# A change to a kernel

A Trainium2 kernel in Tile for eight cores. Each change is traced through the code before it is run; then its result is given, and at the end why.

## The inputs

From the reference program:

~~~python
kernel_name = 'mk_xattn_ffn_d1_seqx_r8_6848a2'
~~~

The reference program's inputs, by name, type and shape, before any split over the cores:

~~~text
x: bfloat16 [4, 256, 256]
ctx_1024: bfloat16 [4, 256, 128]
L0_xattn_in_proj_w: bfloat16 [256, 128]
L0_xattn_conv_w: bfloat16 [256, 4]
L0_xattn_conv_b: bfloat16 [256]
L0_xattn_x_proj_w: bfloat16 [40, 256]
L0_xattn_dt_proj_w: bfloat16 [256, 8]
L0_xattn_dt_proj_b: bfloat16 [256]
L0_xattn_A_log: bfloat16 [256, 16]
L0_xattn_D: bfloat16 [256]
L0_ffn_w_gate: bfloat16 [256, 8]
L0_ffn_w1: bfloat16 [8, 256, 512]
L0_ffn_w3: bfloat16 [8, 256, 512]
L0_ffn_w2: bfloat16 [8, 512, 256]
~~~

## The kernel

This version passes the check below.

~~~python
from contextlib import ExitStack
import concourse.bass as bass
import concourse.tile as tile
from concourse import mybir
from concourse.replica_groups import get_cc_xor_peer_info
F32 = mybir.dt.float32
BF16 = mybir.dt.bfloat16
ACT = mybir.ActivationFunctionType
ALU = mybir.AluOpType
GROUPS = [list(range(8))]
def input_shard_spec():
    ab = ("core_a", "core_b")
    return {
        "x": (ab, "hbm", None),
        "ctx_1024": (ab, None, None),
        "L0_xattn_dt_proj_w": ("hbm", None),
        "L0_xattn_dt_proj_b": ("hbm",),
        "L0_xattn_A_log": ("hbm", None),
        "L0_xattn_D": ("hbm",),
    }
BDVE = (0, 1)
WARM = (1, 1, 1, 2, 2, 2, 2, 0)
def kernel(tc: tile.TileContext, ins: dict, outs: list) -> None:
    nc = tc.nc
    eng = mybir.EngineType
    with (
        tc.sbuf_pool(name="const", bufs=1) as cp,
        tc.sbuf_pool(name="work", bufs=4) as wp,
        tc.manual_schedule(engines={eng.PE, eng.Activation, eng.DVE, eng.Pool, eng.SP}),
    ):
        with ExitStack() as ctx:
            _body(ctx, tc, nc, ins, outs[0], cp, wp)
def _body(ctx, tc, nc, ins, out, cp, wp):
    ctx_sb = cp.tile([128, 2, 128], BF16, name="ctx_sb")
    win_sb = cp.tile([128, 2, 128], BF16, name="win_sb")
    cw_sb = cp.tile([128, 2, 4], BF16, name="cw_sb")
    cb_sb = cp.tile([128, 2], BF16, name="cb_sb")
    xpw_sb = cp.tile([40, 256], BF16, name="xpw_sb")
    dtw_sb = cp.tile([128, 8], BF16, name="dtw_sb")
    dtb_sb = cp.tile([128, 1], BF16, name="dtb_sb")
    alog_sb = cp.tile([128, 16], BF16, name="alog_sb")
    d_sb = cp.tile([128, 1], BF16, name="d_sb")
    x_sb = cp.tile([128, 256], BF16, name="x_sb")
    wg_sb = cp.tile([128, 2, 8], BF16, name="wg_sb")
    w1_sb = cp.tile([128, 8, 2, 512], BF16, name="w1_sb")
    w3_sb = cp.tile([128, 8, 2, 512], BF16, name="w3_sb")
    w2_sb = cp.tile([128, 8, 4, 256], BF16, name="w2_sb")
    nc.sync.dma_start(out=cw_sb[:], in_=ins["L0_xattn_conv_w"].rearrange("(c p) k -> p c k", p=128))
    nc.sync.dma_start(out=win_sb[:], in_=ins["L0_xattn_in_proj_w"].rearrange("(c p) d -> p c d", p=128))
    nc.sync.dma_start(out=ctx_sb[:], in_=ins["ctx_1024"][0].rearrange("(c p) d -> p c d", p=128))
    nc.sync.dma_start(out=xpw_sb[:], in_=ins["L0_xattn_x_proj_w"][:])
    nc.sync.dma_start(out=dtw_sb[:], in_=ins["L0_xattn_dt_proj_w"][:])
    nc.sync.dma_start(out=x_sb[:], in_=ins["x"][0])
    nc.sync.dma_start(out=cb_sb[:], in_=ins["L0_xattn_conv_b"].rearrange("(c p) -> p c", p=128))
    ident = cp.tile([128, 128], BF16, name="ident")
    nc.gpsimd.memset(ident[:], 0.0)
    nc.gpsimd.affine_select(out=ident[:], in_=ident[:], compare_op=ALU.not_equal, fill=1.0, base=0,
                            pattern=[[-1, 128]], channel_multiplier=1)
    nident = cp.tile([128, 128], BF16, name="nident")
    nc.gpsimd.memset(nident[:], 0.0)
    nc.gpsimd.affine_select(out=nident[:], in_=nident[:], compare_op=ALU.not_equal, fill=-1.0, base=0,
                            pattern=[[-1, 128]], channel_multiplier=1)
    nc.sync.dma_start(out=alog_sb[:], in_=ins["L0_xattn_A_log"][:])
    nc.sync.dma_start(out=dtb_sb[:], in_=ins["L0_xattn_dt_proj_b"].rearrange("(p o) -> p o", o=1))
    nc.sync.dma_start(out=d_sb[:], in_=ins["L0_xattn_D"].rearrange("(p o) -> p o", o=1))
    nc.sync.dma_start(out=wg_sb[:], in_=ins["L0_ffn_w_gate"].rearrange("(k p) e -> p k e", p=128))
    for e in range(8):
        nc.sync.dma_start(out=w1_sb[:, e], in_=ins["L0_ffn_w1"][e].rearrange("(k p) i -> p k i", p=128))
        nc.sync.dma_start(out=w3_sb[:, e], in_=ins["L0_ffn_w3"][e].rearrange("(k p) i -> p k i", p=128))
        nc.sync.dma_start(out=w2_sb[:, e], in_=ins["L0_ffn_w2"][e].rearrange("(k p) i -> p k i", p=128))
    slide = cp.tile([128, 248], BF16, name="slide")
    zz = cp.tile([128, 240], BF16, name="zz")
    nc.vector.memset(zz[:], 0.0)
    nc.vector.memset(slide[:], 0.0)
    mhalf = cp.tile([128, 1], F32, name="mhalf")
    nc.vector.memset(mhalf[:], -0.5)
    eps = cp.tile([128, 1], F32, name="eps")
    nc.vector.memset(eps[:], 1e-5)
    hT = cp.tile([128, 260], BF16, name="hT")
    nc.vector.memset(hT[:, 0:4], 0.0)
    dA_bufs = []
    for i in range(4):
        t = cp.tile([128, 2, 256], F32, name=f"dA{i}")
        nc.vector.memset(t[:, :, 0:1], 0.0)
        dA_bufs.append(t)
    gsel = cp.tile([128, 16], BF16, name="gsel")
    e8m = cp.tile([128, 8], BF16, name="e8m")
    cwf = cp.tile([128, 2, 4], F32, name="cwf")
    recv_x = cp.tile([128, 128], BF16, name="recv_x")
    recv_o = [cp.tile([128, n, 256], BF16, name=f"recv_o{i}") for i, n in enumerate((3, 4))]
    for t in recv_o:
        nc.vector.memset(t[:], 0.0)
    scr = cp.tile([128, 1], F32, name="scr")
    nc.scalar.activation(scr[:], mhalf[:], ACT.Silu)
    sel = cp.tile([128, 16, 16, 8], BF16, name="sel")
    nc.gpsimd.tensor_copy(sel[:], nident[:].rearrange("p (g k) -> p g k", k=8).unsqueeze(2).to_broadcast([128, 16, 16, 8]))
    st0 = cp.tile([128, 6], F32, name="st0")
    mv0 = cp.tile([128, 2], F32, name="mv0")
    rs0 = cp.tile([128, 1], F32, name="rs0")
    ve0 = cp.tile([128, 1], F32, name="ve0")
    nb0 = cp.tile([128, 1], F32, name="nb0")
    sz = cp.tile([128, 256], BF16, name="sz")
    wk = cp.tile([128, 2, 4, 128], BF16, name="wk")
    dg = cp.tile([128, 2, 4, 128], BF16, name="dg")
    u = cp.tile([128, 2, 256], BF16, name="u")
    uo = cp.tile([128, 256], BF16, name="uo")
    xpT = cp.tile([128, 2, 40], BF16, name="xpT")
    dtT = cp.tile([8, 128], BF16, name="dtT")
    m_sb = cp.tile([128, 2, 128], BF16, name="m_sb")
    bw = cp.tile([128, 2, 2, 128], BF16, name="bw")
    am = cp.tile([128, 16, 8], BF16, name="am")
    arep = cp.tile([128, 16], F32, name="arep")
    dd = cp.tile([128, 128], BF16, name="dd")
    dd2 = cp.tile([128, 2, 256], BF16, name="dd2")
    bc = cp.tile([128, 2, 256], BF16, name="bc")
    pt = ctx.enter_context(tc.psum_pool(name="pt", bufs=2))
    def small(shape, dtype, name):
        return pt.tile(shape, dtype, name=name, tag="small")
    with tc.psum_pool(name="pro", bufs=1) as pp:
        ht_ps = pp.tile([128, 512], BF16, name="ht_ps")
        wk0_ps = [pp.tile([128, 256], F32, name=f"wk0_ps{i}") for i in range(2)]
        wk1_ps = pp.tile([128, 512], F32, name="wk1_ps")
        xc_ps = [pp.tile([128, 256], F32, name=f"xc_ps{c}") for c in range(2)]
        hT_ps, tp_ps = ht_ps[:, 0:256], ht_ps[:, 256:512]
        warm_ps = small([128, 512], F32, "warm_ps")
        def warm(n, cols):
            for _ in range(n):
                nc.tensor.matmul(warm_ps[:, 0:cols], lhsT=zz[:, 0:128], rhs=zz[:, 0:cols], start=True, stop=True)
        warm(11, 240)
        warm(3, 64)
        mv_ps = small([128, 2, 256], F32, "mv_ps")
        v_ps = mv_ps[:, 1, :]
        with nc.allow_low_precision(reason="0/1 selector"):
            nc.vector.tensor_reduce(out=slide[:, 120:128], in_=ident[:].rearrange("p (n k) -> p k n", k=8),
                                    axis=mybir.AxisListType.X, op=ALU.add)
            nc.vector.tensor_reduce(out=gsel[:], in_=ident[:].rearrange("p (g k) -> p g k", k=8),
                                    axis=mybir.AxisListType.X, op=ALU.add)
        nc.vector.tensor_copy(e8m[:], slide[:, 120:128])
        for c in range(2):
            nc.vector.tensor_tensor(out=dg[:, c], in0=ident[:].unsqueeze(1).to_broadcast([128, 4, 128]),
                                    in1=cw_sb[:, c, :].unsqueeze(2).to_broadcast([128, 4, 128]), op=ALU.mult)
        for i in range(2):
            nc.tensor.matmul(wk0_ps[i][:], lhsT=win_sb[:, 0, :], rhs=dg[:, 0, 2 * i:2 * i + 2].rearrange("p k e -> p (k e)"), start=True, stop=True)
        for c in range(2):
            nc.tensor.transpose(ht_ps[:, c * 128:(c + 1) * 128], ctx_sb[:, c, :], ident[:])
        nc.scalar.copy(wk[:, 0, 0:2].rearrange("p k e -> p (k e)"), wk0_ps[0][:])
        nc.vector.tensor_copy(wk[:, 0, 2:4].rearrange("p k e -> p (k e)"), wk0_ps[1][:])
        nc.scalar.copy(hT[:, 3:259], hT_ps)
        nc.tensor.matmul(wk1_ps[:], lhsT=win_sb[:, 1, :], rhs=dg[:, 1].rearrange("p k e -> p (k e)"), start=True, stop=True)
        nc.tensor.transpose(ht_ps[0:8, 384:512], dtw_sb[:], ident[:])
        nc.scalar.copy(dtT[:], ht_ps[0:8, 384:512])
        nc.vector.tensor_copy(wk[:, 1].rearrange("p k e -> p (k e)"), wk1_ps[:])
        nc.vector.bn_stats(out=st0[:], in_=x_sb[:])
        nc.vector.bn_aggr(out=mv0[:], in_=st0[:])
        nc.vector.tensor_scalar(out=ve0[:], in0=mv0[:, 1:2], scalar1=1e-5, scalar2=None, op0=ALU.add)
        nc.gpsimd.tensor_tensor(out=rs0[:], in0=ve0[:], in1=mhalf[:], op=ALU.pow)
        pid = nc.vector.partition_id()
        half = nc.vector.snap(pid % 2)
        other = nc.vector.snap(1 - half)
        for c in range(2):
            for k in range(4):
                nc.tensor.matmul(xc_ps[c][:], lhsT=wk[:, c, k, :], rhs=hT[:, k:k + 256], start=(k == 0), stop=(k == 3))
            nc.scalar.activation(u[:, c, :], xc_ps[c][:], ACT.Silu, bias=cb_sb[:, c:c + 1])
        for i in range(2):
            nc.tensor.matmul(mv_ps[:, 0, i * 128:(i + 1) * 128], lhsT=xpw_sb[0:8, i * 128:(i + 1) * 128], rhs=dtT[:], start=True, stop=True)
        nc.vector.tensor_copy(m_sb[:].rearrange("p c e -> p (c e)"), mv_ps[:, 0, :])
        for c in range(2):
            nc.tensor.transpose(ht_ps[:, 256 + c * 40:256 + (c + 1) * 40], xpw_sb[:, c * 128:(c + 1) * 128], ident[0:40, 0:40])
        nc.vector.tensor_copy(xpT[:].rearrange("p c k -> p (c k)"), tp_ps[:, 0:80])
        for c in range(2):
            nc.vector.tensor_scalar(out=bw[:, c, 0].rearrange("p (n k) -> p n k", k=8),
                                    in0=xpT[:, c, 8:24].unsqueeze(2).to_broadcast([128, 16, 8]), scalar1=-1.0, scalar2=None, op0=ALU.mult)
            nc.vector.tensor_copy(bw[:, c, 1].rearrange("p (n k) -> p n k", k=8),
                                  xpT[:, c, 24:40].unsqueeze(2).to_broadcast([128, 16, 8]))
        for c in range(2):
            nc.tensor.matmul(v_ps, lhsT=m_sb[:, c, :], rhs=u[:, c, :], start=(c == 0), stop=(c == 1))
        nc.vector.tensor_copy(uo[:], u[:, bass.ds(half, 1), :])
        nc.scalar.activation(dd2[:, 0, :], v_ps, ACT.Softplus, bias=dtb_sb[:])
        bc_ps = small([128, 2, 256], F32, "bc_ps")
        for t in range(2):
            for c in range(2):
                nc.tensor.matmul(bc_ps[:, t, :], lhsT=bw[:, c, t, :], rhs=u[:, c, :], start=(c == 0), stop=(c == 1))
        nc.vector.tensor_tensor(out=am[:], in0=alog_sb[:].unsqueeze(2).to_broadcast([128, 16, 8]),
                                in1=e8m[:].unsqueeze(1).to_broadcast([128, 16, 8]), op=ALU.mult)
        nc.vector.tensor_copy(bc[:], bc_ps[:])
        a_ps = small([128, 16], F32, "a_ps")
        nc.tensor.matmul(a_ps[:], lhsT=am[:].rearrange("p n k -> p (n k)"), rhs=gsel[:], start=True, stop=True)
        nc.vector.tensor_tensor(out=dd2[:, 1, :], in0=dd2[:, 0, :], in1=uo[:], op=ALU.mult)
        nc.scalar.activation(arep[:], a_ps[:], ACT.Exp)
    with tc.psum_pool(name="pbig", bufs=3) as pbig:
        y_ps = small([128, 256], F32, "y_ps")
        reps, cs_t, pend, done_y = {}, {}, [], 0
        def emit_rep(q):
            reps[q] = [pbig.tile([128, 2, 256], F32, name=f"rep{t}") for t in range(2)]
            for t in range(2):
                for i in range(2):
                    nc.tensor.matmul(reps[q][t][:, i, :], lhsT=sel[:, 2 * q + i].rearrange("p n k -> p (n k)"),
                                     rhs=dd2[:, t, :], start=True, stop=True)
        def emit_y(q):
            for i in range(2):
                g = 2 * q + i
                nc.tensor.matmul(y_ps[:], lhsT=slide[:, 120 - 8 * g:248 - 8 * g], rhs=cs_t[q][:, i, :],
                                 start=False, stop=(g == 15))
        def emit_cmul(q, e, gs=(0, 2)):
            if q not in cs_t:
                cs_t[q] = wp.tile([128, 2, 256], BF16, name="cs", bufs=8)
            n = gs[1] - gs[0]
            e.tensor_tensor(out=cs_t[q][:, gs[0]:gs[1], :], in0=s_ts[q][:, gs[0]:gs[1], :],
                            in1=bc[:, 1, :].unsqueeze(1).to_broadcast([128, n, 256]), op=ALU.mult)
        def warm(n, cols):
            for _ in range(n):
                nc.tensor.matmul(warm_ps[:, 0:cols], lhsT=ident[:], rhs=w1_sb[:, 0, 0, 0:cols], start=True, stop=True)
        emit_rep(0)
        emit_rep(1)
        emit_rep(2)
        du_t, b_ts, s_ts = {}, {}, {}
        def emit_du(q):
            du_t[q] = wp.tile([128, 2, 256], BF16, name="du")
            nc.scalar.copy(du_t[q][:], reps[q][1][:])
        def emit_dA(q):
            for i in range(2):
                g = 2 * q + i
                nc.scalar.activation(dA_bufs[q % 4][:, i, 1:256], reps[q][0][:, i, 1:256], ACT.Exp, scale=arep[:, g:g + 1])
        def emit_b(q):
            b_ts[q] = wp.tile([128, 2, 256], BF16, name="b_t")
            (nc.vector if q in BDVE else nc.gpsimd).tensor_tensor(
                out=b_ts[q][:], in0=reps[q][1][:] if q in BDVE else du_t[q][:], in1=bc[:, 0, :].unsqueeze(1).to_broadcast([128, 2, 256]), op=ALU.mult)
        def emit_scan(q):
            s_ts[q] = wp.tile([128, 2, 256], BF16, name="s", bufs=8)
            nc.vector.tensor_tensor_scan(out=s_ts[q][:].rearrange("p g l -> p (g l)"),
                                         data0=dA_bufs[q % 4][:].rearrange("p g l -> p (g l)"),
                                         data1=b_ts[q][:].rearrange("p g l -> p (g l)"), initial=0.0, op0=ALU.mult, op1=ALU.add)
        emit_b(0)
        emit_b(1)
        emit_dA(0)
        emit_dA(1)
        emit_du(2)
        emit_rep(3)
        emit_du(3)
        warm_ps = small([128, 512], F32, "warm_ps")
        pool_order = {0: (2, 3), 1: (4,), 2: (5,), 3: (6, "C1"), 4: (7, "C2"), 5: ("C3",)}
        dve_c = {1: (0,), 4: (4,), 5: (5,), 6: (6,), 7: (7,)}
        y_order = {2: (0,), 4: (1,), 5: (4,), 6: (2, 5), 7: (3,)}
        for q in range(8):
            if q == 1:
                nc.vector.tensor_tensor(out=dd[:], in0=ident[:], in1=d_sb[:].to_broadcast([128, 128]), op=ALU.mult)
                xp = cp.tile([128, 2, 128], BF16, name="xp")
                for i, h in ((0, half), (1, other)):
                    nc.vector.tensor_copy(xp[:, i, :], x_sb[:, bass.ds(h * 128, 128)])
                nc.vector.tensor_scalar(out=nb0[:], in0=mv0[:, 0:1], scalar1=rs0[:], scalar2=-1.0, op0=ALU.mult, op1=ALU.mult)
                nc.tensor.matmul(y_ps[:], lhsT=dd[:], rhs=uo[:], start=True, stop=False)
            emit_scan(q)
            for it in pool_order.get(q, ()):
                if isinstance(it, str):
                    emit_cmul(int(it[1]), nc.gpsimd, (0, 1) if it == "C3" else (0, 2))
                else:
                    if it not in du_t:
                        if it not in reps:
                            emit_rep(it)
                        emit_du(it)
                    emit_b(it)
            if q + 2 < 8:
                if q + 2 not in reps:
                    emit_rep(q + 2)
                emit_dA(q + 2)
            for p in dve_c.get(q, ()):
                emit_cmul(p, nc.vector)
            if q == 6:
                emit_cmul(3, nc.vector, (1, 2))
            if WARM[q]:
                warm(WARM[q], 512)
            for p in y_order.get(q, ()):
                emit_y(p)
        nc.scalar.activation(sz[:], x_sb[:], ACT.Silu, bias=nb0[:], scale=rs0[:])
        emit_y(6)
        emit_y(7)
    bk = ctx.enter_context(tc.psum_pool(name="bk", bufs=6))
    def bank(shape, name):
        return bk.tile(shape, F32, name=name, tag="bank")
    g_own = cp.tile([128, 128], BF16, name="g_own")
    g_oth = cp.tile([128, 128], BF16, name="g_oth")
    nc.vector.tensor_tensor(out=g_oth[:], in0=y_ps[:, bass.ds(other * 128, 128)], in1=sz[:, bass.ds(other * 128, 128)], op=ALU.mult)
    nc.vector.tensor_tensor(out=g_own[:], in0=y_ps[:, bass.ds(half * 128, 128)], in1=sz[:, bass.ds(half * 128, 128)], op=ALU.mult)
    res = [cp.tile([128, 128], BF16, name=f"res{i}") for i in range(2)]
    with tc.collective(replica_groups=GROUPS, shared_outs=[recv_x[:], recv_o[0][:], recv_o[1][:]], sems=3) as cc:
        sx, *so = cc.sems
        for arm in tc.SwitchCoreId([mybir.EngineType.Pool], n=128):
            peer = get_cc_xor_peer_info(arm.logical, 1)
            cc.remote_dma(recv_x[:], g_oth[:], remote_sem=sx, pid=peer.peer_pid, routing_id=peer.peer_routing_id, dma_engine_mask=peer.peer_dma_mask)
            cc.wait_inc(sx, bin(peer.peer_dma_mask).count("1"), acquire=[recv_x[:]])
        st1 = cp.tile([128, 2, 6], F32, name="st1")
        mv1 = cp.tile([128, 2], F32, name="mv1")
        rs1 = cp.tile([128, 1], F32, name="rs1")
        x2_ps = small([128, 2, 128], F32, "x2_ps")
        warm_ps = bank([128, 512], "warm_ps")
        def warm(n, cols):
            for _ in range(n):
                nc.tensor.matmul(warm_ps[:, 0:cols], lhsT=ident[:], rhs=w1_sb[:, 0, 0, 0:cols], start=True, stop=True)
        nc.tensor.matmul(x2_ps[:, 0, :], lhsT=ident[:], rhs=xp[:, 0, :], start=True, stop=False)
        nc.tensor.matmul(x2_ps[:, 0, :], lhsT=g_own[:], rhs=ident[:], start=False, stop=True)
        nc.vector.bn_stats(out=st1[:, 0, :], in_=x2_ps[:, 0, :])
        nc.tensor.matmul(x2_ps[:, 1, :], lhsT=ident[:], rhs=xp[:, 1, :], start=True, stop=False)
        warm(3, 128)
        nc.tensor.matmul(x2_ps[:, 1, :], lhsT=recv_x[:], rhs=ident[:], start=False, stop=True)
        nc.vector.bn_stats(out=st1[:, 1, :], in_=x2_ps[:, 1, :])
        nc.vector.bn_aggr(out=mv1[:], in_=st1[:])
        nc.scalar.activation(rs1[:], mv1[:, 1:2], ACT.Abs_reciprocal_sqrt, bias=eps[:])
        scr2 = cp.tile([128, 1], F32, name="scr2")
        nc.scalar.activation(scr2[:], mhalf[:], ACT.Silu)
        xn = cp.tile([128, 256], BF16, name="xn")
        nc.vector.tensor_scalar(out=xn[:], in0=x2_ps[:].rearrange("p i e -> p (i e)"), scalar1=mv1[:, 0:1], scalar2=rs1[:], op0=ALU.subtract, op1=ALU.mult)
        warm(12, 128)
        xt_ps = small([128, 2, 128], BF16, "xt_ps")
        xT = cp.tile([128, 2, 128], BF16, name="xT")
        for k in range(2):
            nc.tensor.transpose(xt_ps[:, k, :], xn[:, k * 128:(k + 1) * 128], ident[:])
        warm(4, 128)
        nc.vector.tensor_copy(xT[:, bass.ds(half, 1), :], xt_ps[:, 0, :].unsqueeze(1))
        nc.vector.tensor_copy(xT[:, bass.ds(other, 1), :], xt_ps[:, 1, :].unsqueeze(1))
        x2 = cp.tile([128, 256], F32, name="x2")
        for i, h in ((0, half), (1, other)):
            nc.vector.tensor_copy(x2[:, bass.ds(h * 128, 128)], x2_ps[:, i, :])
        a_t, b_t, hh_t = {}, {}, {}
        acc = [None, None]
        def up(e, js=(0, 1, 2, 3)):
            n = len(js) * 128
            a_t[e, js] = bank([128, n], "a")
            b_t[e, js] = bank([128, n], "b")
            for t, w in ((a_t, w1_sb), (b_t, w3_sb)):
                for i, j in enumerate(js):
                    for k in range(2):
                        nc.tensor.matmul(t[e, js][:, i * 128:(i + 1) * 128], lhsT=w[:, e, k, j * 128:(j + 1) * 128],
                                         rhs=xT[:, k, :], start=(k == 0), stop=(k == 1))
        def act(e, js=(0, 1, 2, 3)):
            n = len(js) * 128
            sa = wp.tile([128, n], BF16, name=f"sa{n}")
            nc.scalar.activation(sa[:], a_t[e, js][:], ACT.Silu)
            hh = cp.tile([128, n], BF16, name=f"hh{e}_{js[0]}")
            nc.vector.tensor_tensor(out=hh[:], in0=b_t[e, js][:], in1=sa[:], op=ALU.mult)
            for i, j in enumerate(js):
                hh_t[e, j] = hh[:, i * 128:(i + 1) * 128]
        def down(e, h, pool=small):
            cols = slice(h * 128, (h + 1) * 128)
            o_ps = bank([128, 128], "o") if pool is bank else small([128, 128], F32, "o_ps")
            for j in range(4):
                nc.tensor.matmul(o_ps[:], lhsT=hh_t[e, j], rhs=w2_sb[:, e, j, cols], start=(j == 0), stop=(j == 3))
            src = x2[:, cols] if e == 0 else acc[h][:]
            acc[h] = res[h] if e == 7 else wp.tile([128, 128], F32, name=f"acc{h}")
            nc.vector.scalar_tensor_tensor(out=acc[h][:], in0=o_ps[:], scalar=wt[:, e:e + 1], in1=src, op0=ALU.mult, op1=ALU.add)
        lg_ps = small([128, 8], F32, "lg_ps")
        for k in range(2):
            nc.tensor.matmul(lg_ps[:], lhsT=xT[:, k, :], rhs=wg_sb[:, k, :], start=(k == 0), stop=(k == 1))
        th = cp.tile([128, 8], F32, name="th")
        nc.scalar.activation(th[:], lg_ps[:], ACT.Tanh, scale=1.0 / 30.0)
        up(0)
        m8 = cp.tile([128, 8], F32, name="m8")
        nc.vector.max(out=m8[:], in_=th[:])
        nm = cp.tile([128, 1], F32, name="nm")
        nc.vector.tensor_scalar(out=nm[:], in0=m8[:, 0:1], scalar1=-15.0, scalar2=None, op0=ALU.mult)
        t2 = cp.tile([128, 8], F32, name="t2")
        nc.scalar.activation(t2[:], th[:], ACT.Tanh, scale=15.0, bias=nm[:])
        act(0)
        den = cp.tile([128, 8], F32, name="den")
        nc.vector.tensor_scalar(out=den[:], in0=t2[:], scalar1=-1.0, scalar2=1.0, op0=ALU.mult, op1=ALU.add)
        nc.vector.reciprocal(out=den[:], in_=den[:])
        pr = cp.tile([128, 8], F32, name="pr")
        psum_ = cp.tile([128, 1], F32, name="psum_")
        nc.vector.scalar_tensor_tensor(out=pr[:], in0=t2[:], scalar=1.0, in1=den[:], op0=ALU.add, op1=ALU.mult, accum_out=psum_[:])
        rp = cp.tile([128, 1], F32, name="rp")
        nc.vector.reciprocal(out=rp[:], in_=psum_[:])
        mk = cp.tile([128, 8], F32, name="mk")
        nc.vector.tensor_scalar(out=mk[:], in0=th[:], scalar1=m8[:, 1:2], scalar2=rp[:], op0=ALU.is_ge, op1=ALU.mult)
        wt = cp.tile([128, 8], F32, name="wt")
        nc.vector.tensor_tensor(out=wt[:], in0=mk[:], in1=pr[:], op=ALU.mult)
        up(1)
        act(1)
        up(2)
        for e in range(2, 7):
            act(e)
            down(e - 2, 0)
            down(e - 2, 1)
            if e < 6:
                up(e + 1)
        up(7, (0, 1))
        up(7, (2, 3))
        act(7, (0, 1))
        down(5, 0)
        down(5, 1)
        act(7, (2, 3))
        down(6, 0, bank)
        down(6, 1, bank)
        down(7, 0)
        down(7, 1, bank)
        for arm in tc.SwitchCoreId([mybir.EngineType.Pool], n=128):
            r = arm.logical % 8
            base = arm.logical - r
            if r:
                to = get_cc_xor_peer_info(arm.logical, r)
                far = int(r >= 4)
                for h in range(2):
                    cc.remote_dma(recv_o[far][:, r - (4 if far else 1), h * 128:(h + 1) * 128], res[h][:], remote_sem=so[far],
                                  pid=to.peer_pid, routing_id=to.peer_routing_id, dma_engine_mask=to.peer_dma_mask)
            else:
                for far, ranks in enumerate((range(1, 4), range(4, 8))):
                    total = sum(bin(get_cc_xor_peer_info(base + i, i).peer_dma_mask).count("1") for i in ranks)
                    cc.wait_inc(so[far], 2 * total, acquire=[recv_o[far][:]])
    ov = out.rearrange("b (h p) d -> p (b h) d", p=128)
    nc.sync.dma_start(out=ov[:, 1:4, :], in_=recv_o[0][:])
    nc.sync.dma_start(out=ov[:, 4:8, :], in_=recv_o[1][:])
    for h in range(2):
        nc.scalar.dma_start(out=ov[:, 0, h * 128:(h + 1) * 128], in_=res[h][:])
~~~

## The check

Each version is built for the chip and then run in the instruction-level simulator with its race detector on. The run must end, and the outputs must be finite and agree with the reference within bounds. A version can fail by a data race, a semaphore race, a deadlock, NaN or inf, wrong values, a read of memory that it has not written, or a refusal by the build. The simulator fills memory that was never written with NaN and refuses most reads of bytes that still belong to an earlier tile. Tile gives a tile its slot at its first write; tiles of one tag take their slots in the order in which the code first writes them, while other ready work may be reordered; a deadlock over slots is found when the kernel is built. The race detector takes semaphore waits and drains, with what follows from them, as order. Queue order serves between TensorE's matmuls and transposes, except in the row-tile case below; on another engine it does not order a compute instruction's write after an earlier compute instruction's read, whatever the distance. It also counts as data races, when nothing orders them, two engines on one PSUM bank and 32-partition quadrant, reads included; two matmuls from different row tiles of one tiling mode into one bank and quadrant; and two Pool instructions in which different Q7 cores both read or both write the same 16 partitions, the cores being counted from each operand's start partition. A wait on an engine's compute instruction covers its earlier compute instructions. Most reads of SBUF or PSUM bytes last written under another tensor's name are refused, padding included.

## Change 1, to the kernel above

~~~diff
--- before.py
+++ after.py
@@ -19,6 +19,7 @@
         "L0_xattn_D": ("hbm",),
     }
 BDVE = (0, 1)
+WPRO = (4, 4)
 WARM = (1, 1, 1, 2, 2, 2, 2, 0)
 def kernel(tc: tile.TileContext, ins: dict, outs: list) -> None:
     nc = tc.nc
@@ -88,8 +89,9 @@
     cwf = cp.tile([128, 2, 4], F32, name="cwf")
     recv_x = cp.tile([128, 128], BF16, name="recv_x")
     recv_o = [cp.tile([128, n, 256], BF16, name=f"recv_o{i}") for i, n in enumerate((3, 4))]
-    for t in recv_o:
-        nc.vector.memset(t[:], 0.0)
+    pid = nc.vector.partition_id()
+    half = nc.vector.snap(pid % 2)
+    other = nc.vector.snap(1 - half)
     scr = cp.tile([128, 1], F32, name="scr")
     nc.scalar.activation(scr[:], mhalf[:], ACT.Silu)
     sel = cp.tile([128, 16, 16, 8], BF16, name="sel")
@@ -123,9 +125,9 @@
         xc_ps = [pp.tile([128, 256], F32, name=f"xc_ps{c}") for c in range(2)]
         hT_ps, tp_ps = ht_ps[:, 0:256], ht_ps[:, 256:512]
         warm_ps = small([128, 512], F32, "warm_ps")
-        def warm(n, cols):
+        def warm(n, cols, dst=None):
             for _ in range(n):
-                nc.tensor.matmul(warm_ps[:, 0:cols], lhsT=zz[:, 0:128], rhs=zz[:, 0:cols], start=True, stop=True)
+                nc.tensor.matmul((dst or warm_ps)[:, 0:cols], lhsT=zz[:, 0:128], rhs=zz[:, 0:cols], start=True, stop=True)
         warm(11, 240)
         warm(3, 64)
         mv_ps = small([128, 2, 256], F32, "mv_ps")
@@ -154,9 +156,8 @@
         nc.vector.bn_aggr(out=mv0[:], in_=st0[:])
         nc.vector.tensor_scalar(out=ve0[:], in0=mv0[:, 1:2], scalar1=1e-5, scalar2=None, op0=ALU.add)
         nc.gpsimd.tensor_tensor(out=rs0[:], in0=ve0[:], in1=mhalf[:], op=ALU.pow)
-        pid = nc.vector.partition_id()
-        half = nc.vector.snap(pid % 2)
-        other = nc.vector.snap(1 - half)
+        for t in recv_o:
+            nc.gpsimd.memset(t[:], 0.0)
         for c in range(2):
             for k in range(4):
                 nc.tensor.matmul(xc_ps[c][:], lhsT=wk[:, c, k, :], rhs=hT[:, k:k + 256], start=(k == 0), stop=(k == 3))
@@ -172,6 +173,7 @@
                                     in0=xpT[:, c, 8:24].unsqueeze(2).to_broadcast([128, 16, 8]), scalar1=-1.0, scalar2=None, op0=ALU.mult)
             nc.vector.tensor_copy(bw[:, c, 1].rearrange("p (n k) -> p n k", k=8),
                                   xpT[:, c, 24:40].unsqueeze(2).to_broadcast([128, 16, 8]))
+        warm(WPRO[0], 128, xc_ps[0])
         for c in range(2):
             nc.tensor.matmul(v_ps, lhsT=m_sb[:, c, :], rhs=u[:, c, :], start=(c == 0), stop=(c == 1))
         nc.vector.tensor_copy(uo[:], u[:, bass.ds(half, 1), :])
@@ -180,19 +182,20 @@
         for t in range(2):
             for c in range(2):
                 nc.tensor.matmul(bc_ps[:, t, :], lhsT=bw[:, c, t, :], rhs=u[:, c, :], start=(c == 0), stop=(c == 1))
+        warm(WPRO[1], 128, xc_ps[0])
         nc.vector.tensor_tensor(out=am[:], in0=alog_sb[:].unsqueeze(2).to_broadcast([128, 16, 8]),
                                 in1=e8m[:].unsqueeze(1).to_broadcast([128, 16, 8]), op=ALU.mult)
+        a_ps = mv_ps[:, 0, 0:16]
+        nc.tensor.matmul(a_ps, lhsT=am[:].rearrange("p n k -> p (n k)"), rhs=gsel[:], start=True, stop=True)
+        nc.vector.tensor_tensor(out=dd2[:, 1, :], in0=dd2[:, 0, :], in1=uo[:], op=ALU.mult)
         nc.vector.tensor_copy(bc[:], bc_ps[:])
-        a_ps = small([128, 16], F32, "a_ps")
-        nc.tensor.matmul(a_ps[:], lhsT=am[:].rearrange("p n k -> p (n k)"), rhs=gsel[:], start=True, stop=True)
-        nc.vector.tensor_tensor(out=dd2[:, 1, :], in0=dd2[:, 0, :], in1=uo[:], op=ALU.mult)
-        nc.scalar.activation(arep[:], a_ps[:], ACT.Exp)
+        nc.scalar.activation(arep[:], a_ps, ACT.Exp)
     with tc.psum_pool(name="pbig", bufs=3) as pbig:
         y_ps = small([128, 256], F32, "y_ps")
         reps, cs_t, pend, done_y = {}, {}, [], 0
-        def emit_rep(q):
+        def emit_rep(q, order=(0, 1)):
             reps[q] = [pbig.tile([128, 2, 256], F32, name=f"rep{t}") for t in range(2)]
-            for t in range(2):
+            for t in order:
                 for i in range(2):
                     nc.tensor.matmul(reps[q][t][:, i, :], lhsT=sel[:, 2 * q + i].rearrange("p n k -> p (n k)"),
                                      rhs=dd2[:, t, :], start=True, stop=True)
@@ -211,8 +214,8 @@
             for _ in range(n):
                 nc.tensor.matmul(warm_ps[:, 0:cols], lhsT=ident[:], rhs=w1_sb[:, 0, 0, 0:cols], start=True, stop=True)
         emit_rep(0)
-        emit_rep(1)
-        emit_rep(2)
+        emit_rep(1, (1, 0))
+        emit_rep(2, (1, 0))
         du_t, b_ts, s_ts = {}, {}, {}
         def emit_du(q):
             du_t[q] = wp.tile([128, 2, 256], BF16, name="du")
~~~

### Trace

1. Hunks in order.
 - `WPRO = (4, 4)` is a new constant.
 - The `recv_o` memsets leave DVE's early queue, and `partition_id`, `half`, `other` move there.
 - Prologue `warm` gains `dst`.
 - The `recv_o` memsets reappear on Pool after the `pow`.
 - `warm(WPRO[0], 128, xc_ps[0])` goes before the `v_ps` matmuls, and `warm(WPRO[1], 128, xc_ps[0])` after the `bc_ps` matmuls.
 - `a_ps` becomes `mv_ps[:, 0, 0:16]`, so tag "small" loses one tile. The `bc` copy moves after `dd2[:, 1, :]`.
 - `emit_rep` gains `order`, and q = 1, 2 use `(1, 0)`.

2. Registers: is any value used before it exists, or on another engine? `half` and `other` come from `nc.vector.snap(...)`. Their printed readers are `uo`, `xp`, `g_oth`, `g_own`, `xT` and `x2`, all on `nc.vector` and all later than the new place. No printed line rewrites `pid`, and the values pass through `snap`. Moving them earlier only lengthens their lives.

3. Memset of `recv_o` on Pool: is it legal? The tiles are SBUF BF16, 128 partitions with 3×256 and 4×256 elements. The Trainium skill lists memset among GPSIMD's operations and bars only PSUM. Each Q7 core k writes partitions 16k to 16k+15 for both tiles, starting at partition 0, and the two tiles are disjoint, so no two cores touch the same partitions.

4. Is the memset before every reader and remote writer? The first other users are `shared_outs=[recv_x[:], recv_o[0][:], recv_o[1][:]]`, the remote DMA writes, the `wait_inc` with `acquire=[recv_o[far][:]]`, and the SP stores to `ov`. On a core with `r` nonzero nothing arrives in `recv_o`, so the memset bytes are what SP reads there; that is a tracked write-to-read dependency across Pool and SP.
 On rank 0 the remote writes land after that rank's collective has announced its buffers. The ready signal is not printed. The tiles are named in `shared_outs`, so Tile sees the memset as an earlier access whichever engine ran it.
 Pool's program order alone would not show completion. Locally, though, Pool later runs `emit_b(7)`, DVE's `emit_scan(7)` waits for it, then `emit_cmul(7)` and `emit_y(7)` lead to `g_oth`, for which Pool's `remote_dma` waits. A wait on a Pool compute instruction covers its earlier compute instructions, so the memset is well ahead of the exchange. What stays unseen is only how the ready signal attaches.

5. Pool queue: can the memset block anything? It follows `rs0`, which waits for DVE's `ve0`, and it waits for nothing itself. The next Pool work is `emit_b(2)`. The memset delays that but adds no cycle.

6. `warm(..., dst)`: `(dst or warm_ps)[:, 0:cols]`. With no `dst` it is `warm_ps` as before. With `xc_ps[0]`, a tile object of 128 rows, the expression should pick the tile; its truth method is not printed. The operands are `zz[:, 0:128]` and `zz[:, 0:128]`; `zz` is 240 wide and memset. The output is [128, 128] F32 inside a 256-column tile, 512 of 1024 bytes.

7. `xc_ps[0]` is overwritten: is its data still needed? Its only reader is `nc.scalar.activation(u[:, c, :], xc_ps[c][:], ACT.Silu, ...)` with c = 0. That read precedes the warm in code, so Tile puts a PE wait on it as write-after-read. `xc_ps[1]` is another tile, hence another bank. Each warm has `start=True` and nothing reads the result. Pool "pro" holds 1 + 2 + 1 + 2 = 6 banks, with 2 for "small": 8, unchanged.

8. Does the warm break an open accumulation group? The first four run before the `v_ps` group opens, and the second four after both `bc_ps` groups closed with c = 1. The bits cleared belong to the bank of `xc_ps[0]` only, whose own k = 0..3 group ended earlier.

9. `a_ps` inside `mv_ps`: the bank also holds `v_ps`. The matmul has `start=True`, which clears bits over the whole 2 KiB bank. Does this damage v? The PSUM page of the Trainium skill says bits are cleared and data kept, and the v group is closed with c = 1. The columns are 0:16, v being 256:512, so v's data is intact.

10. Can this matmul collide with the Softplus read of `v_ps` in the same bank? Columns differ but bank and quadrants match, which the skill names a collision even for disjoint columns. Here both go through one tile, `mv_ps`, and Tile's bank tracking serializes two engines on one bank of one tensor. `nc.scalar.activation(dd2[:, 0, :], v_ps, ACT.Softplus, ...)` precedes the matmul in code, so PE waits for it. The earlier DVE reader, the `m_sb` copy of `mv_ps[:, 0, :]`, already precedes the v matmuls through `m_sb`.

11. Does that new wait make a cycle? PE at `a_ps` waits for ACT Softplus and DVE `am`. Softplus waits for the v matmuls, earlier on PE. `am` needs `alog_sb` and `e8m` only. Then DVE does `dd2[:, 1, :]` (Softplus, `uo`) and `bc` (bc matmuls, already past). ACT Exp waits for the `a_ps` matmul. No back edge. `a_ps` is an access pattern already, so dropping `[:]` is consistent in both uses, with 16 columns written and 16 read into `arep`.

12. Tag "small", two slots, by first write: prologue `warm_ps` (0), `mv_ps` (1), `bc_ps` in the slot left by `warm_ps`, then the second `warm_ps` at q = 0 and `y_ps` at q = 1. Free for these two are the slots of `bc_ps`, after the DVE copy, and `mv_ps`, after Exp. Both releases come from instructions ahead of q = 0 on DVE and ACT, needing only PE work already issued. Whichever slot goes first, the other is left for `y_ps`.
 Later `x2_ps` and `xt_ps` take the slots of the second `warm_ps` (last used at q = 6) and `y_ps` (last read by `g_own`), and `lg_ps` and `o_ps` follow. No parity is required.

13. `bc` moved down: who reads it first? `emit_b(0)` on DVE reads `bc[:, 0, :]`, after the copy. `bc_ps` stays held until then, and no "small" tile is first written between.

14. `emit_rep(1, (1, 0))`: both tiles are made in the same order, and only the first writes swap: `rep1` before `rep0`. With names `rep0` and `rep1` as separate tags of 3 slots, q = 0, 1, 2 fill all six banks without waiting on each other. `emit_rep(3)` then needs both slots from q = 0, released by `emit_dA(0)` and `emit_b(0)`, both printed before it. Those depend on `emit_rep(0)`, `arep` and `bc`, not on `emit_rep(3)`. Inputs `dd2[:, 0]` and `dd2[:, 1]` are both written before.

15. Weighing: no fault was followed to a failure. The riskiest new access is the `a_ps` matmul into the bank Softplus reads; it closes by the shared tile `mv_ps` and the code order of `dd2[:, 0, :]`. The residue is the unseen ready signal behind the Pool memset. The forecast is that this version passes with unchanged values.

Verdict before the run: it passes the check (chance of passing: 87 in 100).

### Result

The version passed the check.

## Why change 1 passed

A near version deadlocked:

~~~text
concourse.bass_interp.DeadlockException: Deadlock detected!
Tile bc_ps_288 (needed by I-289, InstMatmult from kernel.py::184) is waiting for a slot of tag 'small' of pool 'pt' (bufs=2); all of that tag's slots are held by mv_ps_237, warm_ps_222.
If the tiles on a line above must be live at the same time, raise bufs= for their tag or give some of them another tag.
Core 0, ins I-290, InstMatmult from kernel.py::184 deadlocked waiting for instruction I-289, InstMatmult from kernel.py::184 to start in instruction I-290
Core 0, ins I-291, InstMatmult from kernel.py::184 deadlocked waiting for instruction I-290, InstMatmult from kernel.py::184 to start in instruction I-291
[cut]
~~~

From that version to this one:

~~~diff
--- before.py
+++ after.py
@@ -126,7 +126,7 @@
         hT_ps, tp_ps = ht_ps[:, 0:256], ht_ps[:, 256:512]
         warm_ps = small([128, 512], F32, "warm_ps")
-        def warm(n, cols):
+        def warm(n, cols, dst=None):
             for _ in range(n):
-                nc.tensor.matmul(warm_ps[:, 0:cols], lhsT=zz[:, 0:128], rhs=zz[:, 0:cols], start=True, stop=True)
+                nc.tensor.matmul((dst or warm_ps)[:, 0:cols], lhsT=zz[:, 0:128], rhs=zz[:, 0:cols], start=True, stop=True)
         warm(11, 240)
         warm(3, 64)
@@ -174,5 +174,5 @@
             nc.vector.tensor_copy(bw[:, c, 1].rearrange("p (n k) -> p n k", k=8),
                                   xpT[:, c, 24:40].unsqueeze(2).to_broadcast([128, 16, 8]))
-        warm(WPRO[0], 128)
+        warm(WPRO[0], 128, xc_ps[0])
         for c in range(2):
             nc.tensor.matmul(v_ps, lhsT=m_sb[:, c, :], rhs=u[:, c, :], start=(c == 0), stop=(c == 1))
@@ -183,5 +183,5 @@
             for c in range(2):
                 nc.tensor.matmul(bc_ps[:, t, :], lhsT=bw[:, c, t, :], rhs=u[:, c, :], start=(c == 0), stop=(c == 1))
-        warm(WPRO[1], 128)
+        warm(WPRO[1], 128, xc_ps[0])
         nc.vector.tensor_tensor(out=am[:], in0=alog_sb[:].unsqueeze(2).to_broadcast([128, 16, 8]),
                                 in1=e8m[:].unsqueeze(1).to_broadcast([128, 16, 8]), op=ALU.mult)
~~~

The place most easily broken is tag "small" of pool `pt`, bufs=2. `warm_ps` and `mv_ps` fill both slots, and `bc_ps` needs one at its first matmul. This change keeps `mv_ps` alive past that point, because `a_ps = mv_ps[:, 0, 0:16]` is written after the bc matmuls and read by the Exp. So `warm_ps` must be finished before them. Its last writer is `warm(3, 64)`, because `warm(WPRO[1], 128, xc_ps[0])` writes a tile of pool "pro" instead.

In the near version `warm(WPRO[1], 128)` wrote `warm_ps` behind the bc matmuls. The message says `bc_ps_288`, needed by I-289, waits while `mv_ps_237` and `warm_ps_222` hold the slots. The later accesses that must end before either slot is released stand behind I-289: on PE the second filler and the `a_ps` matmul, and on ACT the Exp that waits for that matmul. I-290 and I-291 wait in turn. `warm(WPRO[0], 128)` precedes the first `bc_ps` write, so alone it likely would not close the cycle (not run).

`xc_ps[0]` is free for this: its only reader, the Silu into `u`, comes earlier in code, and Tile orders the overwrite after it. The deciding rule is Tile's: a tile's slot is released only after all of its accesses. The message fits it, since it shows both tiles still holding their slots when `bc_ps` needs one for its first write.

The trace in hindsight. The forecast was right. The deciding pieces are step 7, that `xc_ps[0]` has one earlier reader, and step 12, that `bc_ps` goes "in the slot left by `warm_ps`". Step 12 never names `warm(3, 64)` as the last use, nor says that `mv_ps` now outlives the first `bc_ps` write, so the real risk closes only in part; step 15 ranks the Softplus bank first instead.



Step 6 rested on the unprinted truth method of a tile, and step 4 on the unseen ready signal. The pass settles both for this build and checker, not for the chip.

To carry over. When filler matmuls are added or a result is moved into an older PSUM tile, and `tc.manual_schedule` keeps PE in the written order as here, list each tile of the tag with its last access in code, and check that enough of them end before the next tile's first write on the in-order PE queue.
